# A change to a kernel

A Trainium2 kernel in Tile for eight cores. Each change is traced through the code before it is run; then its result is given, and at the end why.

## The reference

~~~python
import numpy as np
import jax
import jax.numpy as jnp
def _softmax(x, axis=-1):
    return jax.nn.softmax(x, axis=axis)
def _gelu(x):
    return jax.nn.gelu(x, approximate=True)
def _silu(x):
    return jax.nn.silu(x)
def _sigmoid(x):
    return jax.nn.sigmoid(x)
def _layernorm(x, axis=-1, eps=1e-05):
    m = jnp.mean(x, axis=axis, keepdims=True)
    v = jnp.var(x, axis=axis, keepdims=True)
    return (x - m) / jnp.sqrt(v + eps)
def _scatter_add(tgt, idx, src, axis=0):
    return tgt.at[idx].add(src)
def _segment_sum(src, seg, n):
    return jax.ops.segment_sum(src, seg, n)
kernel_name = 'mk_seq_preln_d1_jaxref_r4_a450f1'
def setup_float32(seed: int=0):
    np.random.seed(seed)
    _w = jnp.asarray
    def _L0_attn_setup():
        import jax, jax.numpy as jnp
        import numpy as np
        EPS = 1e-05
        def layer_norm(x, w, b):
            mu = jnp.mean(x, axis=-1, keepdims=True)
            var = jnp.var(x, axis=-1, keepdims=True)
            return (x - mu) / jnp.sqrt(var + EPS) * w + b
        key = jax.random.key(0)
        B, N, C = (4, 1024, 256)
        H = 16
        MW = 4 * C
        ks = jax.random.split(key, 8)
        s = 0.02
        return {'x': jax.random.normal(ks[0], (B, N, C), dtype=jnp.float32), 'ln1_w': jnp.ones((C,), jnp.float32), 'ln1_b': jnp.zeros((C,), jnp.float32), 'q_w': jax.random.normal(ks[1], (C, C), jnp.float32) * s, 'q_b': jnp.zeros((C,), jnp.float32), 'k_w': jax.random.normal(ks[2], (C, C), jnp.float32) * s, 'k_b': jnp.zeros((C,), jnp.float32), 'v_w': jax.random.normal(ks[3], (C, C), jnp.float32) * s, 'v_b': jnp.zeros((C,), jnp.float32), 'o_w': jax.random.normal(ks[4], (C, C), jnp.float32) * s, 'o_b': jnp.zeros((C,), jnp.float32), 'ln2_w': jnp.ones((C,), jnp.float32), 'ln2_b': jnp.zeros((C,), jnp.float32), 'fc_w': jax.random.normal(ks[5], (MW, C), jnp.float32) * s, 'fc_b': jnp.zeros((MW,), jnp.float32), 'proj_w': jax.random.normal(ks[6], (C, MW), jnp.float32) * s, 'proj_b': jnp.zeros((C,), jnp.float32)}
    _L0_attn_in = _L0_attn_setup()
    def _L0_ffn_setup():
        import jax, jax.numpy as jnp
        import numpy as np
        HIDDEN = 256
        INTER = 1024
        key = jax.random.key(0)
        k1, k2, k3, k4, k5 = jax.random.split(key, 5)
        hidden_states = jax.random.normal(k1, (4, 512, HIDDEN), dtype=jnp.float32)
        W1 = jax.random.normal(k2, (HIDDEN, INTER), dtype=jnp.float32) * (1.0 / np.sqrt(HIDDEN))
        b1 = jax.random.normal(k3, (INTER,), dtype=jnp.float32) * 0.02
        W2 = jax.random.normal(k4, (INTER, HIDDEN), dtype=jnp.float32) * (1.0 / np.sqrt(INTER))
        b2 = jax.random.normal(k5, (HIDDEN,), dtype=jnp.float32) * 0.02
        return {'hidden_states': hidden_states, 'W1': W1, 'b1': b1, 'W2': W2, 'b2': b2}
    _L0_ffn_in = _L0_ffn_setup()
    _d = {'L0_attn_x': _L0_attn_in['x'], 'L0_attn_ln1_w': _L0_attn_in['ln1_w'], 'L0_attn_ln1_b': _L0_attn_in['ln1_b'], 'L0_attn_q_w': _L0_attn_in['q_w'], 'L0_attn_q_b': _L0_attn_in['q_b'], 'L0_attn_k_w': _L0_attn_in['k_w'], 'L0_attn_k_b': _L0_attn_in['k_b'], 'L0_attn_v_w': _L0_attn_in['v_w'], 'L0_attn_v_b': _L0_attn_in['v_b'], 'L0_attn_o_w': _L0_attn_in['o_w'], 'L0_attn_o_b': _L0_attn_in['o_b'], 'L0_attn_ln2_w': _L0_attn_in['ln2_w'], 'L0_attn_ln2_b': _L0_attn_in['ln2_b'], 'L0_attn_fc_w': _L0_attn_in['fc_w'], 'L0_attn_fc_b': _L0_attn_in['fc_b'], 'L0_attn_proj_w': _L0_attn_in['proj_w'], 'L0_attn_proj_b': _L0_attn_in['proj_b'], 'L0_ffn_W1': _L0_ffn_in['W1'], 'L0_ffn_b1': _L0_ffn_in['b1'], 'L0_ffn_W2': _L0_ffn_in['W2'], 'L0_ffn_b2': _L0_ffn_in['b2']}
    _x0 = _d['L0_attn_x']
    _d['L0_attn_x'] = jax.random.normal(jax.random.fold_in(jax.random.key(0), 1), (8, 1024, 256), dtype=_x0.dtype)
    del _x0
    return _d
def reference_float32(L0_attn_x, L0_attn_ln1_w, L0_attn_ln1_b, L0_attn_q_w, L0_attn_q_b, L0_attn_k_w, L0_attn_k_b, L0_attn_v_w, L0_attn_v_b, L0_attn_o_w, L0_attn_o_b, L0_attn_ln2_w, L0_attn_ln2_b, L0_attn_fc_w, L0_attn_fc_b, L0_attn_proj_w, L0_attn_proj_b, L0_ffn_W1, L0_ffn_b1, L0_ffn_W2, L0_ffn_b2):
    def _L0_attn_ref(x, ln1_w, ln1_b, q_w, q_b, k_w, k_b, v_w, v_b, o_w, o_b, ln2_w, ln2_b, fc_w, fc_b, proj_w, proj_b):
        import jax, jax.numpy as jnp
        import numpy as np
        EPS = 1e-05
        def layer_norm(x, w, b):
            mu = jnp.mean(x, axis=-1, keepdims=True)
            var = jnp.var(x, axis=-1, keepdims=True)
            return (x - mu) / jnp.sqrt(var + EPS) * w + b
        B, N, C = x.shape
        H = 16
        D = C // H
        xn = layer_norm(x, ln1_w, ln1_b)
        q = (xn @ q_w.T + q_b).reshape(B, N, H, D).transpose(0, 2, 1, 3)
        k = (xn @ k_w.T + k_b).reshape(B, N, H, D).transpose(0, 2, 1, 3)
        v = (xn @ v_w.T + v_b).reshape(B, N, H, D).transpose(0, 2, 1, 3)
        q = jax.nn.elu(q) + 1.0
        k = jax.nn.elu(k) + 1.0
        kv = jnp.einsum('bhnd,bhne->bnde', k, v)
        qkv = jnp.einsum('bhnd,bnde->bhne', q, kv)
        k_sum = k.sum(axis=1)
        qk = jnp.einsum('bhnd,bnd->bhn', q, k_sum)
        attn = qkv / qk[..., None]
        attn = attn.transpose(0, 2, 1, 3).reshape(B, N, C)
        attn = attn @ o_w.T + o_b
        x = x + attn
        xn2 = layer_norm(x, ln2_w, ln2_b)
        h = jax.nn.gelu(xn2 @ fc_w.T + fc_b, approximate=False)
        x = x + (h @ proj_w.T + proj_b)
        return x
    def _L0_ffn_ref(hidden_states, W1, b1, W2, b2):
        import jax, jax.numpy as jnp
        import numpy as np
        HIDDEN = 256
        INTER = 1024
        h = jax.nn.relu(jnp.einsum('bsh,hi->bsi', hidden_states, W1) + b1)
        return jnp.einsum('bsi,ih->bsh', h, W2) + b2
    x = L0_attn_x
    x = x + _L0_attn_ref(_layernorm(x, axis=-1), L0_attn_ln1_w, L0_attn_ln1_b, L0_attn_q_w, L0_attn_q_b, L0_attn_k_w, L0_attn_k_b, L0_attn_v_w, L0_attn_v_b, L0_attn_o_w, L0_attn_o_b, L0_attn_ln2_w, L0_attn_ln2_b, L0_attn_fc_w, L0_attn_fc_b, L0_attn_proj_w, L0_attn_proj_b)
    x = x + _L0_ffn_ref(_layernorm(x, axis=-1), L0_ffn_W1, L0_ffn_b1, L0_ffn_W2, L0_ffn_b2)
    return x
_drawn_inputs = setup_float32
def setup_float32(seed=0):
    import zlib
    import numpy as np
    out = dict(_drawn_inputs(seed))
    spreads = {'L0_attn_ln1_w': (1.0, 0.6),
     'L0_attn_ln1_b': (0.0, 0.8),
     'L0_attn_q_b': (0.0, 2.0),
     'L0_attn_k_b': (0.0, 0.8),
     'L0_attn_v_b': (0.0, 0.8),
     'L0_attn_o_b': (0.0, 0.1),
     'L0_attn_ln2_w': (1.0, 0.6),
     'L0_attn_ln2_b': (0.0, 0.8),
     'L0_attn_fc_b': (0.0, 0.464),
     'L0_attn_proj_b': (0.0, 0.1)}
    factors = {'L0_attn_q_w': 8.0,
     'L0_attn_k_w': 8.0,
     'L0_attn_v_w': 4.232,
     'L0_attn_o_w': 4.007,
     'L0_ffn_b1': 8.0,
     'L0_ffn_b2': 6.186}
    for name, (base, spread) in spreads.items():
        noise = np.random.default_rng([zlib.crc32(name.encode()), seed]).standard_normal(out[name].shape)
        drawn = base * np.exp(spread * noise) if base else spread * noise
        out[name] = jnp.asarray(drawn.astype(out[name].dtype))
    for name, factor in factors.items():
        out[name] = (out[name] * factor).astype(out[name].dtype)
    return out
def setup_inputs():
    return {k: jnp.asarray(v).astype(jnp.bfloat16) for k, v in setup_float32(0).items()}
def reference(**inputs):
    out = reference_float32(**{k: v.astype(jnp.float32) for k, v in inputs.items()})
    return jax.tree.map(lambda v: v.astype(jnp.bfloat16), out)
~~~

## The kernel

This version passes the check below.

~~~python
import concourse.libnrt as L
from concourse import mybir
from concourse.masks import make_block_diagonal, make_identity
ACT = mybir.ActivationFunctionType
ALU = mybir.AluOpType
BF = mybir.dt.bfloat16
F32 = mybir.dt.float32
EPS = 1e-5
NG = 4
def input_shard_spec():
    return {"L0_attn_x": (("core_a", "core_b", "hbm"), None, None)}
def kernel(tc, ins, outs):
    nc = tc.nc
    V, S, PL, PE, SY = nc.vector, nc.scalar, nc.gpsimd, nc.tensor, nc.sync
    x, out = ins["L0_attn_x"], outs[0]
    g = {k[3:]: v for k, v in ins.items()}
    outv = out[:, :, :].rearrange("r (p t) c -> p r t c", p=128)
    xv = x[0, :, :].rearrange("(p t) c -> p t c", p=128)
    from contextlib import ExitStack
    with ExitStack() as es:
        cp = es.enter_context(tc.sbuf_pool(name="const", bufs=1))
        wk = es.enter_context(tc.sbuf_pool(name="work", bufs=1))
        ps = es.enter_context(tc.psum_pool(name="psum", bufs=1))
        def psT(shape):
            return ps.tile(shape, BF, name="psT", tag="T", bufs=2)
        def psM(shape):
            return ps.tile(shape, F32, name="psM", tag="mm", bufs=4)
        def psA(shape):
            return ps.tile(shape, F32, name="psA", tag="acc", bufs=2)
        xg = [cp.tile([128, 2, 256], BF, name=f"x{i}") for i in range(NG)]
        for i in range(NG):
            SY.dma_start(out=xg[i][:], in_=xv[:, 2 * i : 2 * i + 2, :])
        raw = {}
        def load_w(eng, name, key, a):
            t = cp.tile([128, a, g[key].shape[1]], BF, name=f"raw_{name}")
            eng.dma_start(out=t[:], in_=g[key][:, :].rearrange("(a p) c -> p a c", p=128))
            raw[name] = t
        load_w(S, "k", "attn_k_w", 2)
        load_w(S, "q", "attn_q_w", 2)
        load_w(S, "v", "attn_v_w", 2)
        load_w(S, "o", "attn_o_w", 2)
        rows = cp.tile([28, 128], BF, name="rows")
        r0 = 0
        for key in ("attn_ln1_w", "attn_ln1_b", "attn_q_b", "attn_v_b", "attn_ln2_w", "attn_ln2_b", "attn_fc_b", "ffn_b1"):
            n = g[key].shape[0] // 128
            PL.dma_start(out=rows[r0 : r0 + n, :], in_=g[key][:].rearrange("(a c) -> a c", c=128))
            r0 += n
        kb2 = cp.tile([2, 256], BF, name="kb2")
        V.memset(kb2[:], 1.0)
        S.dma_start(out=kb2[0:1, :], in_=g["attn_k_b"][:].rearrange("(a c) -> a c", a=1))
        vb1 = cp.tile([1, 256], BF, name="vb1")
        S.dma_start(out=vb1[:], in_=g["attn_v_b"][:].rearrange("(a c) -> a c", a=1))
        qbr = cp.tile([1, 256], BF, name="qbr")
        S.dma_start(out=qbr[:], in_=g["attn_q_b"][:].rearrange("(a c) -> a c", a=1))
        qb2 = cp.tile([2, 256], BF, name="qb2")
        V.memset(qb2[:], 1.0)
        V.tensor_copy(out=qb2[0:1, :].rearrange("p (d h) -> p d h", d=16), in_=qbr[:].rearrange("p (h d) -> p d h", d=16))
        bro = {}
        for key in ("attn_o_b", "attn_proj_b", "ffn_b2"):
            t = cp.tile([128, 256], BF, name=f"b_{key}")
            SY.dma_start(out=t[:], in_=g[key][:].partition_broadcast(128))
            bro[key] = t
        load_w(SY, "fc", "attn_fc_w", 8)
        load_w(SY, "p", "attn_proj_w", 2)
        load_w(SY, "w1", "ffn_W1", 2)
        load_w(SY, "w2", "ffn_W2", 8)
        ident = cp.tile([128, 128], BF, name="ident")
        make_identity(nc, ident[:])
        Kbd = [cp.tile([128, 32, 128], BF, name=f"Kbd{j}") for j in range(2)]
        Qbd = [cp.tile([128, 32, 128], BF, name=f"Qbd{j}") for j in range(2)]
        Va = [cp.tile([128, 32, 17], BF, name=f"Va{j}") for j in range(2)]
        for j in range(2):
            (V if j else PL).memset(Kbd[j][:].bitcast(F32), 0.0)
            (V if j else PL).memset(Qbd[j][:].bitcast(F32), 0.0)
            V.memset(Va[j][:, :, 16:17], 1.0)
        ones = cp.tile([128, 128], BF, name="ones")
        V.memset(ones[:], 1.0)
        nh = cp.tile([128, 2], F32, name="nh")
        V.memset(nh[:], -0.5)
        cbias = cp.tile([128, 2], F32, name="cbias")
        V.memset(cbias[:, 0:1], EPS * EPS / (1.0 + EPS))
        V.memset(cbias[:, 1:2], -1.0)
        cols = cp.tile([128, 28], F32, name="cols")
        pc = psT([128, 28])
        PE.transpose(pc[:], rows[:], ident[0:28, 0:28])
        V.tensor_copy(out=cols[:], in_=pc[:])
        w1s = cp.tile([128, 2], F32, name="w1s")
        V.tensor_scalar(w1s[:], cols[:, 0:2], (1.0 + EPS) ** -0.5, None, ALU.mult)
        w2c, b2c = cols[:, 8:10], cols[:, 10:12]
        fcb, ffb = cols[:, 12:20], cols[:, 20:28]
        wT = {}
        def trans_small(name, eng):
            p = psT([128, 2, 256])
            for cc in range(2):
                for oc in range(2):
                    PE.transpose(p[:, cc, oc * 128 : oc * 128 + 128], raw[name][:, oc, cc * 128 : cc * 128 + 128], ident[:])
            t = cp.tile([128, 2, 256], BF, name=f"wT_{name}")
            if name == "q":
                for cc in range(2):
                    V.tensor_copy(out=t[:, cc, :].rearrange("p (d h) -> p h d", d=16), in_=p[:, cc, :].rearrange("p (h d) -> p h d", d=16))
            elif eng is S:
                S.activation(t[:], p[:], ACT.Copy)
            else:
                V.tensor_copy(out=t[:], in_=p[:])
            wT[name] = t
        zg = [None] * NG
        mv1 = [None] * NG
        y0b = [None] * NG
        xpb = [None] * NG
        xnT = [wk.tile([128, 2, 512], BF, name=f"xnT{h}") for h in range(2)]
        scr = {n: [nc.dram_tensor(f"scr_{n}{i}", [256, 256], BF) for i in range(NG)] for n in "kqva"}
        def row(t):
            return t[:, :].rearrange("(p a) c -> p a c", a=2)
        def stats(src, tag):
            mv = wk.tile([128, 2, 2], F32, name=f"mv{tag}")
            for t in range(2):
                st = wk.tile([128, 6], F32, name="st", tag="st", bufs=4)
                V.bn_stats(out=st[:], in_=src[:, t, :])
                V.bn_aggr(out=mv[:, t, :], in_=st[:])
            return mv
        def rstd_pool(mv, tag):
            ve = wk.tile([128, 2], F32, name=f"ve{tag}")
            PL.tensor_scalar(ve[:], mv[:, :, 1], EPS, None, ALU.add)
            r = wk.tile([128, 2], F32, name=f"r{tag}")
            PL.tensor_tensor(r[:], ve[:], nh[:], ALU.pow)
            return r
        def norm(eng, dst, src, mv, r):
            for t in range(2):
                eng.tensor_scalar(dst[:, t, :], src[:, t, :], mv[:, t, 0:1], r[:, t : t + 1], ALU.subtract, ALU.mult)
        def trans_z(z):
            p = psT([128, 2, 256])
            for cc in range(2):
                for t in range(2):
                    PE.transpose(p[:, cc, t * 128 : t * 128 + 128], z[:, t, cc * 128 : cc * 128 + 128], ident[:])
            return p
        def phase_a(i):
            mv = stats(xg[i], f"a{i}")
            mv1[i] = mv
            lv = wk.tile([128, 2], F32, name=f"lv{i}")
            S.activation(lv[:], mv[:, :, 1], ACT.Ln, bias=cbias[:, 0:1])
            r1 = wk.tile([128, 2], F32, name=f"r1{i}")
            S.activation(r1[:], lv[:], ACT.Exp, scale=-0.5)
            z = wk.tile([128, 2, 256], BF, name=f"z{i}")
            norm(V, z, xg[i], mv, r1)
            zg[i] = z
            p = trans_z(z)
            h, o = i // 2, (i % 2) * 256
            S.activation(xnT[h][:, 0, o : o + 256], p[:, 0, :], ACT.Identity, bias=cols[:, 2:3], scale=w1s[:, 0:1])
            V.tensor_scalar(xnT[h][:, 1, o : o + 256], p[:, 1, :], w1s[:, 1:2], cols[:, 3:4], ALU.mult, ALU.add)
            sl = i % 2
            def proj3(name, brow):
                pp = psM([128, 2, 256])
                for t in range(2):
                    PE.matmul(pp[:, t, :], ones[0 : brow.shape[0], :], brow[:], start=True, stop=False)
                    for cc in range(2):
                        PE.matmul(pp[:, t, :], xnT[h][:, cc, o + t * 128 : o + t * 128 + 128], wT[name][:, cc, :], start=False, stop=cc == 1)
                return pp
            for name, brow in (("k", kb2), ("q", qb2), ("v", vb1)):
                pp = proj3(name, brow)
                r = wk.tile([128, 2, 256], BF, name=f"tm_{name}", tag=f"tm_{name}", bufs=2)
                if name != "v":
                    ek = wk.tile([128, 2, 256], BF, name="ek", tag="ek", bufs=2)
                    S.activation(ek[:], pp[:], ACT.Exp, bias=cbias[:, 1:2])
                    V.scalar_tensor_tensor(r[:], ek[:], 1.0, pp[:], ALU.min, ALU.max)
                else:
                    S.activation(r[:], pp[:], ACT.Copy)
                SY.dma_start(out=row(scr[name][i]), in_=r[:])
                if name == "v":
                    SY.dma_start(out=Va[sl][:, :, 0:16], in_=scr["v"][i][:, :].rearrange("(k u) (h e) -> (u h) k e", u=8, h=16))
                else:
                    dst = Kbd if name == "k" else Qbd
                    src = scr[name][i][:, :].rearrange("(k u) (h d) -> u h k d", u=8, h=16)
                    for u in range(8):
                        SY.dma_start(out=dst[sl][u * 16 : u * 16 + 16, :, u * 16 : u * 16 + 16], in_=src[u])
        at = [None] * NG
        def attn(i):
            sl = i % 2
            ao = wk.tile([128, 32, 16], BF, name="ao", tag="ao", bufs=2)
            for hf in range(2):
                kvp = psM([128, 16, 17])
                for k in range(16):
                    PE.matmul(kvp[:, k, :], Kbd[sl][:, hf * 16 + k, :], Va[sl][:, hf * 16 + k, :], start=True, stop=True)
                kvs = wk.tile([128, 16, 17], BF, name="kvs", tag="kvs", bufs=2)
                S.activation(kvs[:], kvp[:], ACT.Copy)
                op = psM([128, 16, 17])
                for k in range(16):
                    PE.matmul(op[:, k, :], Qbd[sl][:, hf * 16 + k, :], kvs[:, k, :], start=True, stop=True)
                rd = wk.tile([128, 16, 1], F32, name="rd", tag="rd", bufs=2)
                V.reciprocal(rd[:], op[:, :, 16:17])
                V.tensor_tensor(ao[:, hf * 16 : hf * 16 + 16, :], op[:, :, 0:16], rd[:].broadcast_to([128, 16, 16]), ALU.mult)
            SY.dma_start(out=scr["a"][i][:, :].rearrange("(k u) (h e) -> (u h) k e", u=8, h=16), in_=ao[:])
            t = wk.tile([128, 2, 256], BF, name=f"at{i}")
            SY.dma_start(out=t[:], in_=row(scr["a"][i]))
            at[i] = t
        trans_small("k", V)
        trans_small("q", V)
        trans_small("v", S)
        phase_a(0)
        phase_a(1)
        trans_small("o", S)
        def bc(t):
            return t[:].rearrange("p (a c) -> p a c", a=1).broadcast_to([128, 2, 256])
        def prep(i):
            r0_ = rstd_pool(mv1[i], f"y{i}")
            y = wk.tile([128, 2, 256], BF, name="yy", tag="yy", bufs=2)
            norm(PL, y, xg[i], mv1[i], r0_)
            yb = wk.tile([128, 2, 256], BF, name=f"y0b{i}")
            PL.tensor_tensor(yb[:], y[:], bc(bro["attn_o_b"]), ALU.add)
            y0b[i] = yb
            xp = wk.tile([128, 2, 256], BF, name=f"xpb{i}")
            PL.tensor_tensor(xp[:], xg[i][:], bc(bro["attn_proj_b"]), ALU.add)
            xpb[i] = xp
        prep(0)
        prep(1)
        fcT = cp.tile([128, 2, 1024], BF, name="fcT")
        for cc in range(2):
            p = psT([128, 8, 128])
            for hc in range(8):
                PE.transpose(p[:, hc, :], raw["fc"][:, hc, cc * 128 : cc * 128 + 128], ident[:])
            V.tensor_copy(out=fcT[:, cc, :], in_=p[:].rearrange("p a b -> p (a b)"))
        pT = cp.tile([128, 8, 256], BF, name="pT")
        for hh in range(2):
            p = psT([128, 4, 256])
            for hc in range(4):
                for cc in range(2):
                    PE.transpose(p[:, hc, cc * 128 : cc * 128 + 128], raw["p"][:, cc, (hh * 4 + hc) * 128 : (hh * 4 + hc) * 128 + 128], ident[:])
            S.activation(pT[:, hh * 4 : hh * 4 + 4, :], p[:], ACT.Copy)
        x1 = [None] * NG
        xx = [None] * NG
        z2T = [None] * NG
        hT = [None] * NG
        x3 = [None] * NG
        x3b = [None] * NG
        z3T = [None] * NG
        fT = [None] * NG
        def o_stage(i):
            h, o = i // 2, (i % 2) * 256
            p = trans_z(at[i])
            aT = wk.tile([128, 2, 256], BF, name="aT", tag="aT", bufs=2)
            V.tensor_copy(out=aT[:], in_=p[:])
            op = psA([128, 2, 256])
            for t in range(2):
                for j in range(2):
                    PE.matmul(op[:, t, :], aT[:, j, t * 128 : t * 128 + 128], wT["o"][:, j, :], start=j == 0, stop=j == 1)
            a = wk.tile([128, 2, 256], BF, name=f"x1{i}")
            V.tensor_tensor(a[:], op[:], y0b[i][:], ALU.add)
            x1[i] = a
            mv = stats(a, f"b{i}")
            r = rstd_pool(mv, f"b{i}")
            z = wk.tile([128, 2, 256], BF, name="zb", tag="zb", bufs=2)
            norm(V, z, a, mv, r)
            s = wk.tile([128, 2, 256], BF, name=f"xx{i}")
            PL.tensor_tensor(s[:], a[:], xpb[i][:], ALU.add)
            xx[i] = s
            p = trans_z(z)
            t_ = wk.tile([128, 2, 256], BF, name=f"z2T{i}")
            S.activation(t_[:, 0, :], p[:, 0, :], ACT.Identity, bias=b2c[:, 0:1], scale=w2c[:, 0:1])
            V.tensor_scalar(t_[:, 1, :], p[:, 1, :], w2c[:, 1:2], b2c[:, 1:2], ALU.mult, ALU.add)
            z2T[i] = t_
        def up(wt, zt, bias, func, tag, i):
            hdst = wk.tile([128, 8, 256], BF, name=f"{tag}{i}")
            for hp in range(4):
                p = psM([128, 2, 256])
                for u in range(2):
                    hc = hp * 2 + u
                    for cc in range(2):
                        PE.matmul(p[:, u, :], wt[:, cc, hc * 128 : hc * 128 + 128], zt[:, cc, :], start=cc == 0, stop=cc == 1)
                for u in range(2):
                    hc = hp * 2 + u
                    S.activation(hdst[:, hc, :], p[:, u, :], func, bias=bias[:, hc : hc + 1])
            return hdst
        def down(wt, ht):
            p = psA([128, 2, 256])
            for t in range(2):
                for hc in range(8):
                    PE.matmul(p[:, t, :], ht[:, hc, t * 128 : t * 128 + 128], wt[:, hc, :], start=hc == 0, stop=hc == 7)
            return p
        def fc(i):
            hT[i] = up(fcT, z2T[i], fcb, ACT.Gelu, "hT", i)
        def proj(i):
            p = down(pT, hT[i])
            a = wk.tile([128, 2, 256], BF, name=f"x3{i}")
            V.tensor_tensor(a[:], p[:], xx[i][:], ALU.add)
            mv = stats(a, f"c{i}")
            r = rstd_pool(mv, f"c{i}")
            z = wk.tile([128, 2, 256], BF, name="zc", tag="zc", bufs=2)
            norm(V, z, a, mv, r)
            s = wk.tile([128, 2, 256], BF, name=f"x3b{i}")
            PL.tensor_tensor(s[:], a[:], bc(bro["ffn_b2"]), ALU.add)
            x3b[i] = s
            p = trans_z(z)
            t_ = wk.tile([128, 2, 256], BF, name=f"z3T{i}")
            V.tensor_copy(out=t_[:], in_=p[:])
            z3T[i] = t_
        def ffn1(i):
            fT[i] = up(raw["w1"], z3T[i], ffb, ACT.Relu, "fT", i)
        ot = [wk.tile([128, 2, 256], BF, name=f"ot{i}") for i in range(NG)]
        def ffn2(i):
            p = down(raw["w2"], fT[i])
            V.tensor_tensor(ot[i][:], p[:], x3b[i][:], ALU.add)
        attn(0)
        phase_a(2)
        prep(2)
        attn(1)
        phase_a(3)
        prep(3)
        o_stage(0)
        attn(2)
        o_stage(1)
        attn(3)
        o_stage(2)
        o_stage(3)
        for i in range(NG):
            fc(i)
        for i in range(NG):
            proj(i)
        for i in range(NG):
            ffn1(i)
        for i in range(NG):
            ffn2(i)
        every = [cp.tile([128, 8, 2, 256], BF, name=f"every{i}") for i in range(NG)]
        with tc.collective(replica_groups=[list(range(8))], shared_outs=[e[:] for e in every], sems=NG) as cc:
            for arm in tc.SwitchCoreId([mybir.EngineType.Pool, mybir.EngineType.SP], n=128):
                rank = arm.logical % 8
                root = arm.logical - rank
                def phys(r):
                    return L.PhysicalAddress.from_phys(L.logical_to_physical_core_id(root + r, arm.node_id_4), node_id=arm.node_id_4)
                rp = phys(0)
                if rank == 0:
                    cc.wait_entry_barrier(synchronizes=[])
                    nm = sum(bin(L.get_dma_mask_from_physical(phys(r).phys, rp.phys)).count("1") for r in range(1, 8))
                    for i in range(NG):
                        SY.dma_start(out=outv[:, 0, 2 * i : 2 * i + 2, :], in_=ot[i][:])
                        cc.wait_inc(cc.sems[i], nm, acquire=[every[i][:]])
                        SY.dma_start(out=outv[:, 1:8, 2 * i : 2 * i + 2, :], in_=every[i][:, 1:8, :, :])
                else:
                    m = L.get_dma_mask_from_physical(arm.pa.phys, rp.phys)
                    for i in range(NG):
                        cc.remote_dma(every[i][:, rank, :, :], ot[i][:], remote_sem=cc.sems[i], pid=rp.pnc, routing_id=rp.rid, dma_engine_mask=m)
~~~

## The check

Each version is built for the chip and then run in the instruction-level simulator with its race detector on. The run must end, and the outputs must be finite and agree with the reference within bounds. A version can fail by a data race, a semaphore race, a deadlock, NaN or inf, wrong values, a read of memory that it has not written, or a refusal by the build. The simulator fills memory that was never written with NaN and refuses most reads of bytes that still belong to an earlier tile. Tile gives a tile its slot at its first write; tiles of one tag take their slots in the order in which the code first writes them, while other ready work may be reordered; a deadlock over slots is found when the kernel is built. The race detector takes semaphore waits and drains, with what follows from them, as order. Queue order serves between TensorE's matmuls and transposes, except in the row-tile case below; on another engine it does not order a compute instruction's write after an earlier compute instruction's read, whatever the distance. It also counts as data races, when nothing orders them, two engines on one PSUM bank and 32-partition quadrant, reads included; two matmuls from different row tiles of one tiling mode into one bank and quadrant; and two Pool instructions in which different Q7 cores both read or both write the same 16 partitions, the cores being counted from each operand's start partition. A wait on an engine's compute instruction covers its earlier compute instructions. Most reads of SBUF or PSUM bytes last written under another tensor's name are refused, padding included.

## Change 1, to the kernel above

~~~diff
--- before.py
+++ after.py
@@ -36,18 +36,26 @@
             eng.dma_start(out=t[:], in_=g[key][:, :].rearrange("(a p) c -> p a c", p=128))
             raw[name] = t
         load_w(S, "k", "attn_k_w", 2)
+        load_w(S, "v", "attn_v_w", 2)
         load_w(S, "q", "attn_q_w", 2)
-        load_w(S, "v", "attn_v_w", 2)
-        load_w(S, "o", "attn_o_w", 2)
-        rows = cp.tile([28, 128], BF, name="rows")
-        r0 = 0
-        for key in ("attn_ln1_w", "attn_ln1_b", "attn_q_b", "attn_v_b", "attn_ln2_w", "attn_ln2_b", "attn_fc_b", "ffn_b1"):
-            n = g[key].shape[0] // 128
-            PL.dma_start(out=rows[r0 : r0 + n, :], in_=g[key][:].rearrange("(a c) -> a c", c=128))
-            r0 += n
-        kb2 = cp.tile([2, 256], BF, name="kb2")
-        V.memset(kb2[:], 1.0)
-        S.dma_start(out=kb2[0:1, :], in_=g["attn_k_b"][:].rearrange("(a c) -> a c", a=1))
+        rows = {}
+        def load_rows(eng, name, keys):
+            n = sum(g[k].shape[0] // 128 for k in keys)
+            t = cp.tile([n, 128], BF, name=f"rows_{name}")
+            r0 = 0
+            for key in keys:
+                m = g[key].shape[0] // 128
+                eng.dma_start(out=t[r0 : r0 + m, :], in_=g[key][:].rearrange("(a c) -> a c", c=128))
+                r0 += m
+            rows[name] = t
+        load_rows(PL, "a", ("attn_ln1_w", "attn_ln1_b"))
+        def brow(name, key):
+            t = cp.tile([2, 256], BF, name=name)
+            V.memset(t[:], 1.0)
+            src = g[key][:].rearrange("(a c) -> a c", a=1)
+            return t, src
+        kb2, src = brow("kb2", "attn_k_b")
+        S.dma_start(out=kb2[0:1, :], in_=src)
         vb1 = cp.tile([1, 256], BF, name="vb1")
         S.dma_start(out=vb1[:], in_=g["attn_v_b"][:].rearrange("(a c) -> a c", a=1))
         qbr = cp.tile([1, 256], BF, name="qbr")
@@ -55,13 +63,15 @@
         qb2 = cp.tile([2, 256], BF, name="qb2")
         V.memset(qb2[:], 1.0)
         V.tensor_copy(out=qb2[0:1, :].rearrange("p (d h) -> p d h", d=16), in_=qbr[:].rearrange("p (h d) -> p d h", d=16))
+        load_w(SY, "o", "attn_o_w", 2)
+        load_w(SY, "fc", "attn_fc_w", 8)
+        load_w(SY, "p", "attn_proj_w", 2)
         bro = {}
         for key in ("attn_o_b", "attn_proj_b", "ffn_b2"):
             t = cp.tile([128, 256], BF, name=f"b_{key}")
             SY.dma_start(out=t[:], in_=g[key][:].partition_broadcast(128))
             bro[key] = t
-        load_w(SY, "fc", "attn_fc_w", 8)
-        load_w(SY, "p", "attn_proj_w", 2)
+        load_rows(SY, "b", ("attn_ln2_w", "attn_ln2_b", "attn_fc_b", "ffn_b1"))
         load_w(SY, "w1", "ffn_W1", 2)
         load_w(SY, "w2", "ffn_W2", 8)
         ident = cp.tile([128, 128], BF, name="ident")
@@ -69,25 +79,26 @@
         Kbd = [cp.tile([128, 32, 128], BF, name=f"Kbd{j}") for j in range(2)]
         Qbd = [cp.tile([128, 32, 128], BF, name=f"Qbd{j}") for j in range(2)]
         Va = [cp.tile([128, 32, 17], BF, name=f"Va{j}") for j in range(2)]
+        V.memset(Kbd[0][:].bitcast(F32), 0.0)
+        PL.memset(Qbd[0][:].bitcast(F32), 0.0)
         for j in range(2):
-            (V if j else PL).memset(Kbd[j][:].bitcast(F32), 0.0)
-            (V if j else PL).memset(Qbd[j][:].bitcast(F32), 0.0)
             V.memset(Va[j][:, :, 16:17], 1.0)
         ones = cp.tile([128, 128], BF, name="ones")
         V.memset(ones[:], 1.0)
         nh = cp.tile([128, 2], F32, name="nh")
         V.memset(nh[:], -0.5)
-        cbias = cp.tile([128, 2], F32, name="cbias")
-        V.memset(cbias[:, 0:1], EPS * EPS / (1.0 + EPS))
-        V.memset(cbias[:, 1:2], -1.0)
-        cols = cp.tile([128, 28], F32, name="cols")
-        pc = psT([128, 28])
-        PE.transpose(pc[:], rows[:], ident[0:28, 0:28])
-        V.tensor_copy(out=cols[:], in_=pc[:])
+        cbias = cp.tile([128, 1], F32, name="cbias")
+        V.memset(cbias[:], -1.0)
+        def columns(name):
+            n = rows[name].shape[0]
+            t = cp.tile([128, n], F32, name=f"cols_{name}")
+            p = psT([128, n])
+            PE.transpose(p[:], rows[name][:], ident[0:n, 0:n])
+            V.tensor_copy(out=t[:], in_=p[:])
+            return t
+        ca = columns("a")
         w1s = cp.tile([128, 2], F32, name="w1s")
-        V.tensor_scalar(w1s[:], cols[:, 0:2], (1.0 + EPS) ** -0.5, None, ALU.mult)
-        w2c, b2c = cols[:, 8:10], cols[:, 10:12]
-        fcb, ffb = cols[:, 12:20], cols[:, 20:28]
+        V.tensor_scalar(w1s[:], ca[:, 0:2], (1.0 + EPS) ** -0.5, None, ALU.mult)
         wT = {}
         def trans_small(name, eng):
             p = psT([128, 2, 256])
@@ -118,10 +129,10 @@
                 V.bn_stats(out=st[:], in_=src[:, t, :])
                 V.bn_aggr(out=mv[:, t, :], in_=st[:])
             return mv
-        def rstd_pool(mv, tag):
+        def rstd_pool(mv, tag, eps=EPS):
+            r = wk.tile([128, 2], F32, name=f"r{tag}")
             ve = wk.tile([128, 2], F32, name=f"ve{tag}")
-            PL.tensor_scalar(ve[:], mv[:, :, 1], EPS, None, ALU.add)
-            r = wk.tile([128, 2], F32, name=f"r{tag}")
+            V.tensor_scalar(ve[:], mv[:, :, 1], eps, None, ALU.add)
             PL.tensor_tensor(r[:], ve[:], nh[:], ALU.pow)
             return r
         def norm(eng, dst, src, mv, r):
@@ -136,17 +147,14 @@
         def phase_a(i):
             mv = stats(xg[i], f"a{i}")
             mv1[i] = mv
-            lv = wk.tile([128, 2], F32, name=f"lv{i}")
-            S.activation(lv[:], mv[:, :, 1], ACT.Ln, bias=cbias[:, 0:1])
-            r1 = wk.tile([128, 2], F32, name=f"r1{i}")
-            S.activation(r1[:], lv[:], ACT.Exp, scale=-0.5)
-            z = wk.tile([128, 2, 256], BF, name=f"z{i}")
+            r1 = rstd_pool(mv, f"a{i}", EPS * EPS / (1.0 + EPS))
+            z = wk.tile([128, 2, 256], BF, name=f"z{i}", tag="za", bufs=2)
             norm(V, z, xg[i], mv, r1)
             zg[i] = z
             p = trans_z(z)
             h, o = i // 2, (i % 2) * 256
-            S.activation(xnT[h][:, 0, o : o + 256], p[:, 0, :], ACT.Identity, bias=cols[:, 2:3], scale=w1s[:, 0:1])
-            V.tensor_scalar(xnT[h][:, 1, o : o + 256], p[:, 1, :], w1s[:, 1:2], cols[:, 3:4], ALU.mult, ALU.add)
+            S.activation(xnT[h][:, 0, o : o + 256], p[:, 0, :], ACT.Identity, bias=ca[:, 2:3], scale=w1s[:, 0:1])
+            V.tensor_scalar(xnT[h][:, 1, o : o + 256], p[:, 1, :], w1s[:, 1:2], ca[:, 3:4], ALU.mult, ALU.add)
             sl = i % 2
             def proj3(name, brow):
                 pp = psM([128, 2, 256])
@@ -155,16 +163,16 @@
                     for cc in range(2):
                         PE.matmul(pp[:, t, :], xnT[h][:, cc, o + t * 128 : o + t * 128 + 128], wT[name][:, cc, :], start=False, stop=cc == 1)
                 return pp
-            for name, brow in (("k", kb2), ("q", qb2), ("v", vb1)):
+            for name, brow in (("k", kb2), ("v", vb1), ("q", qb2)):
                 pp = proj3(name, brow)
-                r = wk.tile([128, 2, 256], BF, name=f"tm_{name}", tag=f"tm_{name}", bufs=2)
+                r = wk.tile([128, 2, 256], BF, name=f"tm_{name}", tag=f"tm_{name}", bufs=4)
                 if name != "v":
                     ek = wk.tile([128, 2, 256], BF, name="ek", tag="ek", bufs=2)
-                    S.activation(ek[:], pp[:], ACT.Exp, bias=cbias[:, 1:2])
+                    S.activation(ek[:], pp[:], ACT.Exp, bias=cbias[:, 0:1])
                     V.scalar_tensor_tensor(r[:], ek[:], 1.0, pp[:], ALU.min, ALU.max)
                 else:
                     S.activation(r[:], pp[:], ACT.Copy)
-                SY.dma_start(out=row(scr[name][i]), in_=r[:])
+                PL.dma_start(out=row(scr[name][i]), in_=r[:])
                 if name == "v":
                     SY.dma_start(out=Va[sl][:, :, 0:16], in_=scr["v"][i][:, :].rearrange("(k u) (h e) -> (u h) k e", u=8, h=16))
                 else:
@@ -188,16 +196,10 @@
                 rd = wk.tile([128, 16, 1], F32, name="rd", tag="rd", bufs=2)
                 V.reciprocal(rd[:], op[:, :, 16:17])
                 V.tensor_tensor(ao[:, hf * 16 : hf * 16 + 16, :], op[:, :, 0:16], rd[:].broadcast_to([128, 16, 16]), ALU.mult)
-            SY.dma_start(out=scr["a"][i][:, :].rearrange("(k u) (h e) -> (u h) k e", u=8, h=16), in_=ao[:])
+            PL.dma_start(out=scr["a"][i][:, :].rearrange("(k u) (h e) -> (u h) k e", u=8, h=16), in_=ao[:])
             t = wk.tile([128, 2, 256], BF, name=f"at{i}")
-            SY.dma_start(out=t[:], in_=row(scr["a"][i]))
+            PL.dma_start(out=t[:], in_=row(scr["a"][i]))
             at[i] = t
-        trans_small("k", V)
-        trans_small("q", V)
-        trans_small("v", S)
-        phase_a(0)
-        phase_a(1)
-        trans_small("o", S)
         def bc(t):
             return t[:].rearrange("p (a c) -> p a c", a=1).broadcast_to([128, 2, 256])
         def prep(i):
@@ -210,8 +212,20 @@
             xp = wk.tile([128, 2, 256], BF, name=f"xpb{i}")
             PL.tensor_tensor(xp[:], xg[i][:], bc(bro["attn_proj_b"]), ALU.add)
             xpb[i] = xp
+        trans_small("k", V)
+        trans_small("v", S)
+        trans_small("q", V)
+        phase_a(0)
+        PL.memset(Kbd[1][:].bitcast(F32), 0.0)
+        PL.memset(Qbd[1][:].bitcast(F32), 0.0)
+        phase_a(1)
+        phase_a(2)
+        phase_a(3)
+        attn(0)
+        trans_small("o", V)
         prep(0)
-        prep(1)
+        cb = columns("b")
+        w2c, b2c, fcb, ffb = cb[:, 0:2], cb[:, 2:4], cb[:, 4:12], cb[:, 12:20]
         fcT = cp.tile([128, 2, 1024], BF, name="fcT")
         for cc in range(2):
             p = psT([128, 8, 128])
@@ -258,7 +272,7 @@
             V.tensor_scalar(t_[:, 1, :], p[:, 1, :], w2c[:, 1:2], b2c[:, 1:2], ALU.mult, ALU.add)
             z2T[i] = t_
         def up(wt, zt, bias, func, tag, i):
-            hdst = wk.tile([128, 8, 256], BF, name=f"{tag}{i}")
+            hdst = wk.tile([128, 8, 256], BF, name=f"{tag}{i}", tag=tag, bufs=3 if tag == "hT" else 2)
             for hp in range(4):
                 p = psM([128, 2, 256])
                 for u in range(2):
@@ -298,26 +312,32 @@
         def ffn2(i):
             p = down(raw["w2"], fT[i])
             V.tensor_tensor(ot[i][:], p[:], x3b[i][:], ALU.add)
-        attn(0)
-        phase_a(2)
+        o_stage(0)
+        attn(1)
+        prep(1)
+        o_stage(1)
+        attn(2)
         prep(2)
-        attn(1)
-        phase_a(3)
+        o_stage(2)
+        attn(3)
         prep(3)
-        o_stage(0)
-        attn(2)
-        o_stage(1)
-        attn(3)
-        o_stage(2)
         o_stage(3)
-        for i in range(NG):
-            fc(i)
-        for i in range(NG):
-            proj(i)
-        for i in range(NG):
-            ffn1(i)
-        for i in range(NG):
-            ffn2(i)
+        fc(0)
+        fc(1)
+        proj(0)
+        fc(2)
+        proj(1)
+        ffn1(0)
+        fc(3)
+        proj(2)
+        ffn1(1)
+        ffn2(0)
+        proj(3)
+        ffn1(2)
+        ffn2(1)
+        ffn1(3)
+        ffn2(2)
+        ffn2(3)
         every = [cp.tile([128, 8, 2, 256], BF, name=f"every{i}") for i in range(NG)]
         with tc.collective(replica_groups=[list(range(8))], shared_outs=[e[:] for e in every], sems=NG) as cc:
             for arm in tc.SwitchCoreId([mybir.EngineType.Pool, mybir.EngineType.SP], n=128):
~~~

### Trace

**Step 1. Inventory, in diff order.**
- Weight loads: v before q on `S`; `o`, `fc`, `p` on `SY`.
- `rows` [28,128] becomes `rows_a` (loaded by `PL`) and `rows_b` (loaded by `SY`). A helper `brow` makes `kb2`.
- Memsets: `Kbd[0]` on V and `Qbd[0]` on Pool stay early. `Kbd[1]` and `Qbd[1]` go later, to Pool.
- `cbias` shrinks to [128,1]. `columns(name)` makes `ca` and later `cb`, through psum tag "T".
- `rstd_pool` takes `eps`, and its add goes to V. `phase_a` uses it instead of Ln/Exp. `z` gets tag "za", bufs=2.
- Projection order is k, v, q. `tm_*` gets bufs=4. The scratch stores, and both DMAs through `scr["a"]`, go to Pool's queue.
- Calls: `phase_a(0)` to `phase_a(3)`, then `attn(0)`, `trans_small("o", V)`, `prep(0)`, `columns("b")`.
- `up` gets tags hT (3) and fT (2). The tail is interleaved across groups.

**Step 2. Bias rows and columns.** `load_rows(PL, "a", ...)` has n = 2 + 2 = 4. `ca[:, 0:2]` is ln1_w and `ca[:, 2:4]` is ln1_b, matching `bias=ca[:, 2:3]` and `cols 3:4`. For "b", n = 2 + 2 + 8 + 8 = 20, and `cb[:, 0:2], cb[:, 2:4], cb[:, 4:12], cb[:, 12:20]` cover it exactly. The transposes have 4 and 20 output columns, both even, so the Trainium skill's PSUM page rule that 2-byte transposes write two slots as one word leaves no odd remainder. The dropped q_b and v_b rows have no remaining reader among the printed lines: `cols` 4:8 was never sliced.

**Step 3. `kb2` and names.** `brow` memsets both rows to 1.0, then `S.dma_start(out=kb2[0:1, :], in_=src)` overwrites row 0. Row 1 stays at one, giving bias + 1 against `ones[0:2, :]`. Inside `phase_a`, `brow` is a loop variable local to that function, so the helper is not disturbed. `w2c`, `b2c`, `fcb`, `ffb` are closure names assigned before the first `o_stage(0)`. All are bound in time.

**Step 4. The new rstd in phase_a.** `EPS * EPS / (1.0 + EPS)` is the constant that `cbias` column 0 held, and exp(-0.5·ln(v+c)) equals (v+c)^-0.5. V writes `ve`, Pool raises it to `nh` = -0.5 and writes `r`. All operands are [128,2] F32 in SBUF, so the Pool operand is not PSUM. `cbias[:, 0:1]` now holds -1.0, and the Exp reads that column. Tile names `ra{i}` and `vea{i}` do not clash with the y, b and c ones. The values are unchanged.

**Step 5. Tagged tiles.** Could a slot wait close a cycle? "za": `z` of group 2 takes the slot of group 0, whose last reader is `trans_z` in `phase_a(0)`; `zg` is stored but never read in the printed lines. "hT", 3 slots: `fc(3)` takes hT0's slot, last read by `proj(0)`, which is written earlier. "fT", 2 slots: `ffn1(2)` takes fT0's slot, last read by `ffn2(0)`, earlier; `ffn1(3)` follows `ffn2(1)`. Each release precedes its claim in code order, so there is no cycle. PSUM stays at 2 + 4 + 2 banks.

**Step 6. Space.** `tm_*` grows by 3 tags × 2 × 1 KiB = 6 KiB per partition. `z` shrinks by 2 KiB, hT by 4 KiB and fT by 8 KiB. The total falls.

**Step 7. Moved memsets.** `PL.memset(Kbd[1]...)` and its `Qbd[1]` twin come after `phase_a(0)`, which touches only index 0, and before `phase_a(1)`, the first writer of index 1's diagonal blocks. The off-diagonal zeros of both are written before any matmul reads them. Pool operands start at partition 0 and span 128 partitions, so each Q7 core stays on its own partitions.

**Step 8. Two-slot operands with four phases ahead of the first attn.** `sl = i % 2` selects the buffers in both `phase_a` and `attn`. `Kbd`, `Qbd` and `Va` are lists of two fixed `cp` tiles, not rotating tags, so the builder has no fresh slot to hand out. Trips in code order:
- `phase_a(0)`, sl 0: `Kbd[0]`, `Va[0]`, `Qbd[0]` take group 0 from `scr[...][0]`.
- `phase_a(1)`, sl 1: index 1 takes group 1.
- `phase_a(2)`, sl 0: `SY.dma_start(out=dst[sl][u * 16 : u * 16 + 16, :, u * 16 : u * 16 + 16], in_=src[u])` for u = 0..7 writes the same eight diagonal blocks of `Kbd[0]` and `Qbd[0]`, now with group 2. `Va[0][:, :, 0:16]` is also overwritten.
- `phase_a(3)`, sl 1: index 1 takes group 3.
- `attn(0)`, sl 0: `PE.matmul(kvp[:, k, :], Kbd[sl][:, hf * 16 + k, :], Va[sl][...])` reads index 0.

Is there any read of group 0 between the first and third trips? The only readers of these tiles are in `attn`, and the earlier code had `attn(0)` before `phase_a(2)`; the diff removes that order. Dependencies are traced in code order, so the read in `attn(0)` waits for the group 2 writes.

**Step 9. What follows.** `attn(0)` computes group 2's attention and stores it in `scr["a"][0]`, so `at0` holds what `at2` will hold. `attn(1)` reads index 1 and gets group 3's. `attn(2)` and `attn(3)` are right, since nothing overwrites index 0 or 1 later. The tiles are initialised and the denominators remain sums of positive products, so nothing is NaN. The accesses are ordered as repeated writes followed by a read, so this is no race.

**Step 10. Is the error large enough?** `o_stage(0)` adds `at0`, projected by `o_w`, to `y0b[0]`. Attention depends on each token's own q, k and v across heads; the reference keeps n separate in `'bhnd,bhne->bnde'`. Tokens at `xv` positions t = 0..3 of each p thus receive the term of t = 4..7. With v_w at about 0.085 over 256 normalised inputs, v varies by more than 1 per token before averaging over heads, and o_w at about 0.08 carries a few tenths into the residual. That passes into layernorm, the gelu MLP and the ffn. Half of all rows are off by far more than bf16 rounding. The exact bounds are not printed.

**Step 11. DMA queues.** `PL.dma_start(out=row(scr[name][i]), in_=r[:])` is bf16 to bf16, so there is no cast. The readback on `SY` depends on the same DRAM bytes, across queues now; the Trainium skill's DMA page gives the completion semaphore as the only order, and Tile generates the semaphores. How the builder follows `nc.dram_tensor` is not in the printed lines. The `scr["a"]` pair shares Pool's queue, which by itself does not order this read after this write, so it rests on the same tracking.

**Step 12. Weighing.** Builds, slots and column indices close. The overwritten `Kbd[0]`, `Qbd[0]`, `Va[0]` and their index 1 twins are certain on every schedule. A gap in DRAM tracking is only possible and is not shown. The forecast is a run that ends with finite but wrong outputs in groups 0 and 1.

Verdict before the run: it gives wrong values (chance of passing: 3 in 100).

### Result

The version gave wrong values.

~~~text
AssertionError: relative error 3.411399e-01 > 2e-2
assert 0.34113986333623525 < 0.02
~~~

## Trying a fix

Steps 8 and 9 found this fault: `phase_a(2)` and `phase_a(3)` refill both index sets before `attn(0)`, so groups 0 and 1 get the attention of groups 2 and 3. The relative error of 0.341 against a bound of 0.02 is that. The refill must follow the reads; the projections need not move, since `scr` has four entries per name.

~~~diff
--- before.py
+++ after.py
@@ -174,11 +174,15 @@
                     S.activation(r[:], pp[:], ACT.Copy)
                 PL.dma_start(out=row(scr[name][i]), in_=r[:])
-                if name == "v":
-                    SY.dma_start(out=Va[sl][:, :, 0:16], in_=scr["v"][i][:, :].rearrange("(k u) (h e) -> (u h) k e", u=8, h=16))
-                else:
-                    dst = Kbd if name == "k" else Qbd
-                    src = scr[name][i][:, :].rearrange("(k u) (h d) -> u h k d", u=8, h=16)
-                    for u in range(8):
-                        SY.dma_start(out=dst[sl][u * 16 : u * 16 + 16, :, u * 16 : u * 16 + 16], in_=src[u])
+                if i < 2:
+                    fetch(name, i)
+        def fetch(name, i):
+            sl = i % 2
+            if name == "v":
+                SY.dma_start(out=Va[sl][:, :, 0:16], in_=scr["v"][i][:, :].rearrange("(k u) (h e) -> (u h) k e", u=8, h=16))
+            else:
+                dst = Kbd if name == "k" else Qbd
+                src = scr[name][i][:, :].rearrange("(k u) (h d) -> u h k d", u=8, h=16)
+                for u in range(8):
+                    SY.dma_start(out=dst[sl][u * 16 : u * 16 + 16, :, u * 16 : u * 16 + 16], in_=src[u])
         at = [None] * NG
         def attn(i):
@@ -201,4 +205,7 @@
             PL.dma_start(out=t[:], in_=row(scr["a"][i]))
             at[i] = t
+            if i + 2 < NG:
+                for name in ("k", "v", "q"):
+                    fetch(name, i + 2)
         def bc(t):
             return t[:].rearrange("p (a c) -> p a c", a=1).broadcast_to([128, 2, 256])
~~~

Groups 0 and 1 are fetched in their phases, groups 2 and 3 after the matmuls of `attn(0)` and `attn(1)`, so each attention reads its own group. All four phases still precede `attn(0)`. No tile is added, so space and PSUM stay. The refills wait for reads that need only earlier fetches, so no cycle arises. The remaining risk is a race in the moved fetches, but the scratch and tile dependencies are of the kinds that passed before. Chance of passing: 91 in 100.

The patched version passed the check.

The patch cures the fault: the run confirms finite outputs within bounds and no race reported, though the patched version was not run on a chip. The projections of all four groups stay ahead of `attn(0)`, but the fetches of groups 2 and 3 now follow `attn(0)` and `attn(1)`. That gives up an overlap that two fixed buffers cannot hold. The moved queues and memsets passed only together; no run tested one alone.

## Why change 1 failed

The rule comes from the code: `Kbd`, `Qbd` and `Va` are plain `cp` tiles, and a read returns the last write traced before it. Tile keeps that order, so no race is reported. The first kernel was protected by `attn(0)` before `phase_a(2)` and `attn(1)` before `phase_a(3)`. A chip would compute the same wrong result, since the program itself names the wrong data; not run there.

The trace in hindsight. Step 8 decided it, by running the four trips over two buffers; step 9 followed the data to `at0`. Recounted and holding: in step 6, `tm_*` grows 6 KiB while `z`, hT and fT shrink 2, 4 and 8 KiB; in step 2, columns 4 and 20; in step 5, PSUM 2 + 4 + 2 banks, with the hT and fT releases before their claims. Step 10 estimated a size without knowing the limit, and the run showed it exceeded. Step 11 left DRAM tracking across queues to unseen builder code; the patched version still stores `scr` from Pool's queue and reads the k, q and v parts on `SY`, and no race was reported, so the doubt closes for the check only. The patched version also keeps the moved memsets, the new `rstd_pool` and the tags.

To carry over. When producers are hoisted ahead of consumers, check for each fixed buffer selected by an index such as `i % 2` that every read of one group stands in the code before the first write of the next group into that buffer. Counting the groups written before the very first read is not enough, since a later refill can still stand before a later group's read. Tile orders the accesses to such a buffer but does not rotate it.
